# A change to a kernel

A Trainium2 kernel in raw Bass. Each change is traced through the code before it is run; then its result is given, and at the end why.

## The inputs

From the reference program:

~~~python
kernel_name = 'mk_adj_preln_d2_adj_64_abb032'
_drawn_inputs = setup_inputs
def setup_inputs(seed: int = 0):
    np.random.seed(seed)
    _w = jnp.asarray
    def _rec_inputs():
        import jax
        import jax.numpy as jnp
        _gk = jax.random.key(seed)
        x = -0.006082 + 1.001 * jax.random.normal(jax.random.fold_in(_gk, 1), (8192, 64), jnp.float32)
        _a = jax.random.bernoulli(jax.random.fold_in(_gk, 2), 0.000976562, (8192, 8192))
        _a = jnp.logical_or(_a, jnp.swapaxes(_a, -1, -2))
        _a = jnp.logical_or(_a, jnp.eye(8192, dtype=bool))
        adj = _a.astype(jnp.int32)
        return x, adj
    x, adj = _rec_inputs()
    def _L0_gnn_setup():
        import jax, jax.numpy as jnp
        import numpy as np
        ALPHA = 0.2
        NEG_INF = -9000000000000000.0
        key = jax.random.key(seed)
        k1, k2, k3, k4 = jax.random.split(key, 4)
        N, F_IN, F_OUT = (1024, 64, 64)
        h = jax.random.normal(k1, (N, F_IN), dtype=jnp.float32)
        adj = jax.random.randint(k2, (N, N), 0, 2, dtype=jnp.int32)
        lim_W = 1.414 * np.sqrt(6.0 / (F_IN + F_OUT))
        W = jax.random.uniform(k3, (F_IN, F_OUT), minval=-lim_W, maxval=lim_W, dtype=jnp.float32)
        lim_a = 1.414 * np.sqrt(6.0 / (2 * F_OUT + 1))
        a = jax.random.uniform(k4, (2 * F_OUT, 1), minval=-lim_a, maxval=lim_a, dtype=jnp.float32)
        return {'h': h, 'adj': adj, 'W': W, 'a': a}
    _L0_gnn_all = _L0_gnn_setup()
    _L0_gnn_in = {k: v for k, v in _L0_gnn_all.items() if k in ('W', 'a', )}
    del _L0_gnn_all
    def _L1_gnn_setup():
        import jax, jax.numpy as jnp
        import numpy as np
        N = 8192
        F_IN = 64
        F_OUT = 64
        ALPHA = 0.2
        NEG_INF = -9000000000000000.0
        key = jax.random.key(seed)
        k1, k2, k3, k4 = jax.random.split(key, 4)
        h = jax.random.normal(k1, (N, F_IN), dtype=jnp.float32)
        adj = jax.random.randint(k2, (N, N), 0, 2, dtype=jnp.int32)
        W = jax.random.normal(k3, (F_OUT, F_IN), dtype=jnp.float32) * (1.0 / np.sqrt(F_IN))
        a = jax.random.normal(k4, (2 * F_OUT,), dtype=jnp.float32) * (1.0 / np.sqrt(2 * F_OUT))
        return {'h': h, 'adj': adj, 'W': W, 'a': a}
    _L1_gnn_all = _L1_gnn_setup()
    _L1_gnn_in = {k: v for k, v in _L1_gnn_all.items() if k in ('W', 'a', )}
    del _L1_gnn_all
    return {
        "x": x,
        "adj": adj,
        "L0_gnn_W": _L0_gnn_in["W"],
        "L0_gnn_a": _L0_gnn_in["a"],
        "L1_gnn_W": _L1_gnn_in["W"],
        "L1_gnn_a": _L1_gnn_in["a"],
    }
def setup_inputs(seed=0):
    import zlib
    import numpy as np
    out = dict(_drawn_inputs(seed))
    spreads = {}
    factors = {}
    for name, (base, spread) in spreads.items():
        noise = np.random.default_rng([zlib.crc32(name.encode()), seed]).standard_normal(out[name].shape)
        drawn = base * np.exp(spread * noise) if base else spread * noise
        out[name] = jnp.asarray(drawn.astype(out[name].dtype))
    for name, factor in factors.items():
        out[name] = (out[name] * factor).astype(out[name].dtype)
    return out
~~~

## The kernel

This version passes the check below. Parts that the changes do not touch are left out, as marked.

~~~python
from contextlib import ExitStack
import numpy as np
import concourse.bass as bass
from concourse import mybir
ALU = mybir.AluOpType
ACT = mybir.ActivationFunctionType
AX = mybir.AxisListType
F32 = mybir.dt.float32
BF16 = mybir.dt.bfloat16
FP16 = mybir.dt.float16
FP8 = mybir.dt.float8e4
I32 = mybir.dt.int32
U16 = mybir.dt.uint16
U8 = mybir.dt.uint8
P = 128
LEAK = 0.2
EPS = 1e-5
BITS = 16
MARK = 0x40
MARKS = 0x4040
STEEP = 1e20
SPREAD = 12.0
TALL = 16.0
SEED = 2.0 ** -80
FAR = 1e30
ABOVE = 1.0001
def gat2_kernel(nc, x, adj, w0, a0, w1, a1, out):
    N, F = x.shape
    TILES = N // P
    GT = 4
    GROUP = GT * P
    GROUPS = N // GROUP
    GTS = (4, 8)
    LGROUPS = tuple(TILES // gt for gt in GTS)
    CTS = (8, 4)
    CHUNKS = tuple(TILES // ct for ct in CTS)
    UTS = (32, 16)
    UNPACKED = 2
    CPU = 4
    BLOCK = CTS[0] * GTS[0] * P
    LAYER = (0, LGROUPS[0] * CHUNKS[0])
    WPT = P // BITS
    LW = 1024
    LT = LW // P
    STEPS = N // LW
    GSTEPS = GT * STEPS
    PACE = GSTEPS // CHUNKS[0]
    AHEAD = 6 * PACE
    NAT = 8
    STAGES = 8
    OWN_BANKS = 2
    H = F + 1
    PARTS = 2
    PIECE = PARTS * H
    COLS = (0, PIECE, 2 * PIECE, 3 * PIECE)
    TOP = 2.0 ** 14
    QT = TILES // 4
    QB = QT // GT
    SB = 8
    SPLITS = TILES // SB
    TOG = 4
    EARLY = 3
    SPANS = (((0, 4),), ((0, EARLY), (EARLY, 4)))
    TURN = (0, 4)
    PROJ = (2, 6)
    ALL = 2 * GSTEPS
    FINISH = 6
    assert GSTEPS == 2 * GROUPS and NAT == 8 and AHEAD == 24 and STAGES == 8
    assert all(c % TOG == 0 and u == CPU * ct and BLOCK == ct * gt * P
               for c, u, ct, gt in zip(CHUNKS, UTS, CTS, GTS))
    def steps_at(c, limit):
        return [s for s in range(AHEAD + c * PACE, AHEAD + (c + 1) * PACE) if s < limit]
    def words_at(c, limit):
        done = [s + 1 for s in range(AHEAD + (c - 2) * PACE, AHEAD + (c - 1) * PACE) if (s + 1) % STEPS == 0]
        return [d // STEPS - 1 for d in done if d <= limit]
    def own_tiles(L, g, c):
        if L == 1:
            return int(c % 4 != 3 and not (isinstance(g, int) and g == 0 and c < 4))
        return int(c % 2 == 1 or (isinstance(g, int) and g >= GROUPS - 2))
    def own_up_to(L, g, c):
        here = sum(own_tiles(L, g, k) for k in range(c + 1))
        usual = sum(own_tiles(0, 0, k) for k in range(CHUNKS[0]))
        before_last = (GROUPS - 2) * usual
        if L == 1:
            start = before_last + 2 * CHUNKS[0]
            if isinstance(g, int) and g == 0:
                return start + here
            first, each = [sum(own_tiles(1, h, k) for k in range(CHUNKS[1])) for h in range(2)]
            return (g - 1) * each + (start + first + here)
        if isinstance(g, int) and g >= GROUPS - 2:
            return before_last + (g - (GROUPS - 2)) * CHUNKS[0] + here
        return g * usual + here
    def chunk(L, g, c):
        return g * CHUNKS[L] + (LAYER[L] + c)
    def where(L, r, e, side):
        if L == 0:
            return r, e
        q = 2 * r + e
        early = q < 3 * OWN_BANKS
        return q // 3 + (6 if early and side else 0), q % 3
    def last_in_bank(L, r, side):
        bank = where(L, r, 1, side)[0]
        return max(k for k in range(GTS[L]) if bank in (where(L, k, 0, side)[0], where(L, k, 1, side)[0]))
    with ExitStack() as ctx:
        def sb(name, shape, dt):
            return ctx.enter_context(nc.sbuf_tensor(name, shape, dt))
        def sem(name):
            return ctx.enter_context(nc.semaphore(name))
        x1 = nc.dram_tensor("x1_scratch", (N, F), F32)
        s_dram = nc.dram_tensor("s_scratch", (2, N), F32)
        d_dram = nc.dram_tensor("d_scratch", (2, N), F32)
        y_general = nc.dram_tensor("y_general", (2, N, F), F32)
        psum = ctx.enter_context(nc.psum_tensor("psum", [P, 8, 512], F32))
        words = sb("words", [P, TILES, N // BITS], U16)
        parts = (sb("parts_d", [P, TILES, PARTS, H], FP16),
                 sb("parts_g", [P, TILES, PARTS, H], FP16))
        work = sb("work", [P, UNPACKED * CPU * BLOCK], U8)
        toggle = sb("toggle", [P, TOG * BLOCK], U8)
        stream = sb("stream", [P, STAGES + NAT, LW], BF16)
        stage = stream[:, 0:STAGES, :]
        natural = stream[:, STAGES:STAGES + NAT, :]
        s_row0 = sb("s_row", [P, 2, GROUP], F32)
        sums0 = sb("sums", [P, GT, 2 * PARTS, H], F32)
        total0 = sb("total", [P, GT, H], F32)
        x_tile0 = sb("x_tile", [P, GT, F], F32)
        y_tile0 = sb("y_tile", [P, GT, F], F32)
        hneg0 = sb("hneg", [P, GT, F], F32)
        th0 = sb("th", [P, GT, F], F32)
        ex0 = sb("ex", [P, GT, F], F32)
        tmp0 = sb("tmp", [P, GT, F], F32)
        rden0 = sb("rden", [P, GT, 1], F32)
        rden1 = sb("rden1", [P, GTS[1], 1], F32)
        ident = sb("ident", [P, P], F32)
# ... lines 134 to 159 left out
        shift = sb("shift", [P, 4], F32)
        minus_d = sb("minus_d", [P, TILES], F32)
        bits = [work.rearrange("p (s j i) -> p s j i", s=UNPACKED, j=ut) for ut in UTS]
        tog = [toggle.rearrange("p (s j i) -> p s j i", s=TOG, j=ct) for ct in CTS]
        stage_f = stream.rearrange("p s w -> p (s w)").bitcast(F32)
        big = GTS[1]
        at = [0]
        def later(width):
            at[0] += width
            assert at[0] <= (STAGES + NAT) * LW // 2
            return stage_f[:, at[0] - width:at[0]]
        s_row1 = later(2 * big * P).rearrange("p (s i) -> p s i", s=2)
        sums1 = later(big * 2 * PARTS * H).rearrange("p (t k h) -> p t k h", t=big, k=2 * PARTS)
        total1 = later(big * H).rearrange("p (t h) -> p t h", t=big)
        x_tile1, y_tile1, hneg1, th1, ex1, tmp1 = [later(big * F).rearrange("p (t f) -> p t f", t=big) for _ in range(6)]
        s_rows = (s_row0, s_row1)
        sums_of = (sums0, sums1)
        total_of = (total0, total1)
# ... lines 178 to 202 left out
        LC = 8
# ... lines 204 to 232 left out
        std_ready = sem("std_ready")
        turned = sem("turned")
        ht_ready = sem("ht_ready")
        wh_mm = sem("wh_mm")
        s_turn = sem("s_turn")
        s_copied = sem("s_copied")
        s_stored = sem("s_stored")
        factors = sem("factors")
        wh_free = sem("wh_free")
        wsq_ready = sem("wsq_ready")
        wnorm_mm = sem("wnorm_mm")
        wnorm_ready = sem("wnorm_ready")
        tall_ready = sem("tall_ready")
        dmax_part = sem("dmax_part")
        dmax_ready = sem("dmax_ready")
        exp_in = sem("exp_in")
        exp_ready = sem("exp_ready")
        whmean_mm = sem("whmean_mm")
        seed_step = sem("seed_step")
        seed_ready = sem("seed_ready")
        scaled = [sem("scaled_dve"), sem("scaled_pool")]
        hi_ready = [sem("hi_dve"), sem("hi_pool")]
        parts_ready = [sem("parts_dve"), sem("parts_pool")]
        stage_in = [sem(f"stage_in{s}") for s in range(STAGES)]
        conv = sem("conv")
        packed = sem("packed")
        stored = sem("stored")
        row_in = sem("row_in")
        sign_ready = sem("sign_ready")
        signs_dve = sem("signs_dve")
        chunk_used = sem("chunk_used")
        unpacked = sem("unpacked")
        anded = sem("anded")
        masks_ready = sem("masks_ready")
        bank_done = sem("bank_done")
        bank_free = sem("bank_free")
        sums_free = sem("sums_free")
        neg_ready = sem("neg_ready")
        tanh_ready = sem("tanh_ready")
        finish_step = sem("finish_step")
        y_ready = sem("y_ready")
        xt_in = sem("xt_in")
        y_stored = sem("y_stored")
        tail_act = sem("tail_act")
        tail_dve = sem("tail_dve")
        tail_step = sem("tail_step")
        tail_neg = sem("tail_neg")
        tail_tanh = sem("tail_tanh")
        tail_y = sem("tail_y")
        def pair(name):
            return [sem(f"{name}_{l}") for l in range(2)]
        unsafe_ready = sem("unsafe_ready")
        gen_d_turn = pair("gen_d_turn")
        gen_d_copied = pair("gen_d_copied")
        gen_d_stored = pair("gen_d_stored")
        gen_x_in = pair("gen_x_in")
        gen_in = pair("gen_in")
        gen_masked = pair("gen_masked")
        gen_scores = pair("gen_scores")
        gen_probs = pair("gen_probs")
        gen_turned = pair("gen_turned")
# ... lines 294 to 301 left out
        LAST = LGROUPS[1] - 1
        TAIL = GTS[1] // 2
        TAIL_ACT = [q for q in range(2 * GTS[1]) if q // 3 % 2 == 0]
        TAIL_DVE = [q for q in range(2 * GTS[1]) if q // 3 % 2 == 1]
        def tail_sums(q):
            return sums_of[1][:, q // 2, PARTS * (q % 2):PARTS * (q % 2 + 1), :].rearrange("p k h -> p (k h)")
        def tail_factor(q):
            return uv[:, q % 2, LAST * GTS[1] + q // 2:LAST * GTS[1] + q // 2 + 1]
        def tail_row_done(eng, r):
            last = last_in_bank(1, r, 1)
            if last < GTS[1] - 1:
                eng.wait_ge(bank_done, LAST * (GTS[1] - 1) + (LGROUPS[0] * (GTS[0] - 1) + last + 1))
            else:
                eng.wait_ge(chunk_used, chunk(1, LAST, CHUNKS[1] - 1) + (TOG + 1))
        def when_unsafe(eng, L, body):
            eng.wait_ge(unsafe_ready, L + 1)
            flag_value = eng.value_load(unsafe[0:1, L:L + 1], min_val=0, max_val=2)
            with eng.If(flag_value > 0):
                body()
        def settled(eng):
            eng.sem_inc(apart, 1)
        adj_t = adj.rearrange("(r p) (l w) -> r p l w", p=P, w=LW)
# ... lines 324 to 327 left out
        def _(sp):
# ... lines 329 to 333 left out
            def load_x(L, q0, q1):
                src = src_of[L].rearrange("(t p) f -> p t f", p=P)
                for q in range(q0, q1):
                    sp.dma_start(xall[L][:, q * QT:(q + 1) * QT, :], src[:, q * QT:(q + 1) * QT, :]).then_inc(x_in[q], 16)
            def store_s(L):
                sp.wait_ge(s_copied, L + 1)
                sp.dma_start(s_dram[L].rearrange("(t p) -> t p", p=P), s_turned).then_inc(s_stored, 16)
                sp.wait_ge(s_stored, 16 * (L + 1))
            def move(L, g):
                gg = g + L * LGROUPS[0]
                gt = GTS[L]
                src = src_of[L].rearrange("(t p) f -> p t f", p=P)
                dst = dst_of[L].rearrange("(t p) f -> p t f", p=P)
                if not (isinstance(g, int) and gg == 0):
                    sp.wait_ge(finish_step, gg * FINISH)
                settled(sp)
                sp.dma_start(x_tiles[L][:, :, :], src[:, bass.ds(g * gt, gt), :]).then_inc(xt_in, 16)
                sp.wait_ge(y_ready, gg + 1)
# ... lines 352 to 355 left out
            def load_row(L, g):
                gg = g + L * LGROUPS[0]
                rows = GTS[L] * P
                if not (isinstance(g, int) and g + L == 0):
                    sp.wait_ge(row_in, gg * 16)
                into = s_rows[L]
                sp.dma_start(into[:, g % 2, :] if isinstance(g, int) else into[:, bass.ds(g % 2, 1), :].rearrange("p o i -> p (o i)"),
                             s_dram[L:L + 1, bass.ds(g * rows, rows)].to_broadcast((P, rows))).then_inc(row_in, 16)
            def general(L):
                sp.wait_ge(gen_d_copied[L], 1)
# ... lines 366 to 383 left out
            def replace(L, q0, q1, nth):
                rows = slice(q0 * QT * P, q1 * QT * P)
                sp.dma_start(dst_of[L][rows, :], y_general[L][rows, :]).then_inc(gen_fixed[L], 16)
                sp.wait_ge(gen_fixed[L], 16 * nth)
# ... lines 388 to 394 left out
            with sp.Fori(2, GROUPS) as g:
                sp.wait_ge(masks_ready, (g - 1) * CHUNKS[0])
                settled(sp)
                load_row(0, g)
# ... lines 399 to 410 left out
            with sp.Fori(2, LGROUPS[1]) as g:
                sp.wait_ge(masks_ready, (g - 1) * CHUNKS[1] + LAYER[1])
                settled(sp)
                load_row(1, g)
                move(1, g - 2)
            move(1, LGROUPS[1] - 2)
            sp.wait_ge(finish_step, (LGROUPS[0] + LAST) * FINISH)
            sp.dma_start(x_tiles[1][:, :, :], src_of[1].rearrange("(t p) f -> p t f", p=P)[:, LAST * GTS[1]:TILES, :]
                         ).then_inc(xt_in, 16)
            for h in range(2):
                t0 = LAST * GTS[1] + h * TAIL
                sp.wait_ge(tail_y, h + 1)
                sp.dma_start(dst_of[1].rearrange("(t p) f -> p t f", p=P)[:, t0:t0 + TAIL, :],
                             y_tiles[1][:, h * TAIL:(h + 1) * TAIL, :]).then_inc(y_stored, 16)
            sp.wait_ge(y_stored, (LGROUPS[0] + LAST + 2) * 16)
            when_unsafe(sp, 1, lambda: replace(1, 0, 4, 1))
        @block.scalar
        def _(act):
            act.sem_inc(stored, 2)
            act.sem_inc(bank_free, GT)
            def store_words(g, k):
                r = g * GT + k
                act.wait_ge(packed, (r + 1) * STEPS + NAT)
                settled(act)
                nc.scalar.copy(words[:, :, bass.ds(r * WPT, WPT)],
                               psum[:, 4 + k % 2, 0:TILES * WPT].rearrange("p (t w) -> p t w", t=TILES)
                               ).then_inc(stored, 1)
            def square_of(L, q):
                act.wait_ge(centred, 4 * L + q + 1)
                if L == 1 and q >= 2:
                    act.wait_ge(var_sums, 4 * L + q - 1)
                nc.scalar.activation(square[L][q], xall[L][:, q * QT:(q + 1) * QT, :], ACT.Square
                                     ).then_inc(squared, 1)
            def root(L, span):
                q0, q1 = SPANS[L][span]
                t = slice(q0 * QT, q1 * QT)
                act.wait_ge(var_ready, L + span + 1)
                nc.scalar.activation(std[:, t], var[:, t], ACT.Sqrt).then_inc(std_ready, 1)
            def rectify(L, b0, b1):
                for b in range(b0, b1):
                    act.wait_ge(turned, L * GROUPS + b + 1)
                    nc.scalar.activation(ht[:, b % 2, :], psum[:, TURN[L] + b % 2, 0:2 * P], ACT.Relu
                                         ).then_inc(ht_ready, 1)
                    if L == 0 and b % 8 == 7:
                        store_words(0, b // 8)
            def prepare(L):
# ... lines 457 to 464 left out
                def round_off(i):
                    for k in range(2):
                        for e in range(2):
                            act.wait_ge(scaled[e], i * 2 + (L * SPLITS + k + 1))
                            settled(act)
                            nc.scalar.copy(parts[e][:, bass.ds((i * 2 + k) * SB, SB), 0, 0:F],
                                           rest[:, e, k, :, :]).then_inc(hi_ready[e], 1)
# ... lines 472 to 474 left out
                        round_off(i)
                        if i > 0:
                            store_words(0, i + 2)
                else:
                    with act.Fori(0, SPLITS // 2) as i:
                        round_off(i)
            def general(L):
                act.wait_ge(gen_d_turn[L], 1)
                nc.scalar.copy(d_turned, psum[0:TILES, TURN[L] + 1, 0:P]).then_inc(gen_d_copied[L], 1)
                with act.Fori(0, TILES) as r:
                    for c in range(LC):
                        act.wait_ge(gen_scores[L], r * LC + (c + 1))
                        settled(act)
                        nc.scalar.activation(scores[c], scores[c], ACT.Exp, bias=minus_max).then_inc(gen_probs[L], 1)
                    for c in range(LC):
                        act.wait_ge(gen_turned[L], r * LC + (c + 1))
                        act.wait_ge(gen_mm[L], r * LC + (c + 1))
                        settled(act)
                        nc.scalar.copy(probs_t, psum[:, 0:2, :].rearrange("p b (t i) -> p (b t) i", i=P)
                                       ).then_inc(gen_lhs[L], 1)
                    act.wait_ge(gen_neg[L], r + 1)
                    settled(act)
                    nc.scalar.activation(th0[:, 0, :], hneg0[:, 0, :], ACT.Tanh, scale=0.5).then_inc(gen_tanh[L], 1)
                act.wait_ge(gen_y[L], TILES)
            def signs(L, g, c):
                n = chunk(L, g, c)
                act.wait_ge(chunk_used, n + 1)
                row = (s_rows[L][:, g % 2, :] if isinstance(g, int)
                       else s_rows[L][:, bass.ds(g % 2, 1), :].rearrange("p o i -> p (o i)"))
                settled(act)
                for j in range(CTS[L] - own_tiles(L, g, c)):
                    t = c * CTS[L] + j
                    ins = nc.scalar.activation(tog[L][:, c % TOG, j, :], row, ACT.Relu,
                                               scale=STEEP, bias=steep_d[:, t:t + 1])
                ins.then_inc(sign_ready, 1)
            def take_sums(L, g, side):
                gt = GTS[L]
                act.wait_ge(sums_free, g + (L * LGROUPS[0] + 1))
                for r in range(gt):
                    last = last_in_bank(L, r, side)
                    if last < gt - 1:
                        act.wait_ge(bank_done, g * (gt - 1) + (L * LGROUPS[0] * (GTS[0] - 1) + last + 1))
                    else:
                        act.wait_ge(chunk_used, chunk(L, g, CHUNKS[L] - 1) + (TOG + 1))
                    settled(act)
                    for e in range(2):
                        bank, third = where(L, r, e, side)
                        ins = nc.scalar.activation(sums_of[L][:, r, PARTS * e:PARTS * (e + 1), :].rearrange("p k h -> p (k h)"),
                                                   psum[:, bank, COLS[third]:COLS[third + 1]], ACT.Copy,
                                                   scale=uv[:, e, bass.ds(g * GTS[L] + r, 1)])
                    ins.then_inc(bank_free, 1)
            def tanh(L, g):
                act.wait_ge(neg_ready, g + (L * LGROUPS[0] + 1))
                settled(act)
                nc.scalar.activation(th_of[L][:, :, :], hneg_of[L][:, :, :], ACT.Tanh, scale=0.5)
                nc.scalar.activation(ex_of[L][:, :, :], hneg_of[L][:, :, :], ACT.Exp).then_inc(tanh_ready, 1)
            def group(L, g, limit, first, side=0):
                act.wait_ge(row_in, (g + (L * LGROUPS[0] + 1)) * 16)
                for c in range(CHUNKS[L]):
                    signs(L, g, c)
                    if L == 0:
                        for k in words_at(c, limit):
                            store_words(g + 1, k)
                    if not first:
                        if L == 0 and c == 1:
                            take_sums(0, g - 1, 0)
                        if L == 0 and c == 5:
                            tanh(0, g - 1)
                        if L == 1 and c == 2:
                            take_sums(1, g - 1, 1 - side)
                        if L == 1 and c == 13:
                            tanh(1, g - 1)
            act.wait_ge(const_dve, 2)
# ... lines 548 to 554 left out
            group(0, 0, ALL, True)
            with act.Fori(1, GROUPS - 2) as g:
                group(0, g, ALL, False)
            group(0, GROUPS - 2, GSTEPS, False)
# ... lines 559 to 569 left out
            rectify(1, EARLY * QB, GROUPS)
            prepare(1)
            group(1, 0, 0, True)
            with act.Fori(0, LGROUPS[1] // 2 - 1) as h:
                group(1, h * 2 + 1, 0, False, 1)
                group(1, h * 2 + 2, 0, False, 0)
            group(1, LGROUPS[1] - 1, 0, False, 1)
            act.wait_ge(sums_free, LAST + (LGROUPS[0] + 1))
            for q in TAIL_ACT:
                tail_row_done(act, q // 2)
                bank, third = where(1, q // 2, q % 2, 1)
                nc.scalar.activation(tail_sums(q), psum[:, bank, COLS[third]:COLS[third + 1]], ACT.Copy,
                                     scale=tail_factor(q)).then_inc(tail_act, 1)
            for h in range(2):
                rows = slice(h * TAIL, (h + 1) * TAIL)
                act.wait_ge(tail_neg, h + 1)
                nc.scalar.activation(th_of[1][:, rows, :], hneg_of[1][:, rows, :], ACT.Tanh, scale=0.5)
                nc.scalar.activation(ex_of[1][:, rows, :], hneg_of[1][:, rows, :], ACT.Exp).then_inc(tail_tanh, 1)
        @block.gpsimd
        def _(pool):
            nc.gpsimd.memset(ident[:, :], 0.0).then_inc(const_pool, 1)
            pool.wait_ge(const_pool, 1)
            nc.gpsimd.affine_select(out=ident[:, :], in_=ident[:, :], compare_op=ALU.not_equal, fill=1.0, base=0,
                                    pattern=[[-1, P]], channel_multiplier=1).then_inc(const_pool, 1)
            def load_adj(row_tile, first_step, steps=range(STEPS)):
                for s in steps:
                    slot = s % STAGES
                    pool.wait_ge(conv, first_step + (s + 1))
                    pool.dma_start(stage[:, slot, :], adj_t[bass.ds(row_tile, 1), :, s, :].rearrange("r p w -> (r p) w")
                                 ).then_inc(stage_in[slot], 16)
            def reduce_tops(L):
                pool.wait_ge(dmax_part, L + 1)
                nc.gpsimd.partition_all_reduce(top[:, :], tops[:, :], P,
                                               bass.bass_isa.ReduceOp.max).then_inc(dmax_ready, 1)
            pool.wait_ge(x_in[2], 16)
            for r in range(GT - 1):
                load_adj(r, r * STEPS)
            load_adj(GT - 1, (GT - 1) * STEPS, range(0, STEPS // 2))
            reduce_tops(0)
            load_adj(GT - 1, (GT - 1) * STEPS, range(STEPS // 2, STEPS))
            with pool.Fori(GT, TILES) as r:
                load_adj(r, r * STEPS)
            reduce_tops(1)
        @block.vector
        def _(dve):
            dve.sem_inc(conv, STAGES)
            dve.sem_inc(wh_free, 2)
            dve.sem_inc(parts_ready[0], 2)
            dve.sem_inc(parts_ready[1], 2)
            dve.sem_inc(sums_free, 1)
            links = [0]
            def link(ins):
                links[0] += 1
                ins.then_inc(chain, 1)
                dve.wait_ge(chain, links[0])
            def constants():
                nc.vector.memset(ones[:, :], 1.0)
                nc.vector.memset(waug[:, :, :, :], 0.0)
                nc.vector.memset(ones_w[:, :], 1.0)
                nc.vector.memset(seed[:, F:H], SEED)
                nc.vector.memset(seed_w[:, :], 0.0).then_inc(const_dve, 1)
                by_bit = power.rearrange("p (b w e) -> p b w e", b=8, w=WPT)
                for b in range(8):
                    for e in range(2):
                        ins = nc.vector.memset(by_bit[:, b, :, e], float(2 ** (b + 8 * e)))
                link(ins)
                dve.wait_ge(const_pool, 2)
                link(nc.vector.tensor_tensor(hot, ident[:, :], power, ALU.mult))
                link(nc.vector.tensor_reduce(packing_sum, hot.rearrange("p (b w e) -> p w b e", b=8, w=WPT), AX.XY,
                                             ALU.add))
                nc.vector.tensor_copy(pack_w[:, :], packing_sum).then_inc(const_dve, 1)
                dve.wait_ge(const_pe, 1)
                nc.vector.tensor_copy(wcol[:, :, :], psum[0:F, 0, 0:2 * F].rearrange("p (l f) -> p l f", l=2)
# ... lines 643 to 649 left out
            def convert(eights, s):
                dve.wait_ge(stage_in[s % STAGES], (eights + (s // STAGES + 1)) * 16)
                dve.wait_ge(packed, eights * 8 + (s + 1))
                nc.vector.tensor_scalar(natural[:, s % NAT, :], stage[:, s % STAGES, :], 0.0, None,
                                        ALU.is_gt).then_inc(conv, 1)
            def centre(L, q):
                t = slice(q * QT, (q + 1) * QT)
                dve.wait_ge(x_in[q], 16 * (L + 1))
                link(nc.vector.tensor_reduce(mean[:, t], xall[L][:, t, :], AX.X, ALU.add))
                link(nc.vector.tensor_scalar(mean[:, t], mean[:, t], -1.0 / F, None, ALU.mult))
                nc.vector.tensor_tensor(xall[L][:, t, :], xall[L][:, t, :],
                                        mean[:, t].unsqueeze(2).to_broadcast((P, QT, F)),
                                        ALU.add).then_inc(centred, 1)
            def spread_of(L, q):
                t = slice(q * QT, (q + 1) * QT)
                dve.wait_ge(squared, 4 * L + q + 1)
                nc.vector.tensor_reduce(var[:, t], square[L][q], AX.X, ALU.add).then_inc(var_sums, 1)
            def variance(L, span):
                q0, q1 = SPANS[L][span]
                t = slice(q0 * QT, q1 * QT)
                dve.wait_ge(var_sums, 4 * L + q1)
                nc.vector.tensor_scalar(var[:, t], var[:, t], 1.0 / F, EPS, ALU.mult, ALU.add).then_inc(var_ready, 1)
            def invert_std(L, span):
                q0, q1 = SPANS[L][span]
                t = slice(q0 * QT, q1 * QT)
                dve.wait_ge(std_ready, L + span + 1)
                link(nc.vector.reciprocal(rstd[:, t], std[:, t]))
                link(nc.vector.tensor_tensor(newton[:, t], rstd[:, t], rstd[:, t], ALU.mult))
                link(nc.vector.tensor_tensor(newton[:, t], newton[:, t], var[:, t], ALU.mult))
                link(nc.vector.tensor_scalar(newton[:, t], newton[:, t], -0.5, 1.5, ALU.mult, ALU.add))
                link(nc.vector.tensor_tensor(rstd[:, t], rstd[:, t], newton[:, t], ALU.mult))
            def take_wh(L, i):
                for k in range(QB):
# ... lines 683 to 685 left out
                    dve.wait_ge(wh_mm, b + (L * GROUPS + 1))
                    got = psum[:, PROJ[L] + k % 2, 0:GT * (F + 2)].rearrange("p (t f) -> p t f", t=GT)
                    t = bass.ds(b * GT, GT)
                    nc.vector.tensor_tensor(wh[:, t, :], got[:, :, 0:F],
                                            rstd[:, t].unsqueeze(2).to_broadcast((P, GT, F)), ALU.mult)
                    nc.vector.tensor_tensor(sd[:, t, :], got[:, :, F:F + 2],
                                            rstd[:, t].unsqueeze(2).to_broadcast((P, GT, 2)),
                                            ALU.mult).then_inc(wh_free, 1)
            def prepare(L):
                dve.wait_ge(wh_free, 2 + (L + 1) * GROUPS)
                link(nc.vector.tensor_scalar(minus_d[:, :], sd[:, :, 1], -1.0, None, ALU.mult))
                nc.vector.tensor_reduce(tops[:, 0:1], sd[:, :, 1], AX.X, ALU.max)
                nc.vector.tensor_reduce(tops[:, 1:2], minus_d[:, :], AX.X, ALU.max).then_inc(dmax_part, 1)
                if L == 0:
                    for s in range(20, 28):
# ... lines 701 to 778 left out
            GEN_STEPS = 5 * LC + 6 + 3 * LC + LC + 2 + 7
            HALF = LC // 2
            def general(L):
                dve.sem_inc(gen_masked[L], 1)
                with dve.Fori(0, TILES) as r:
                    done = [0]
                    def link(ins, rolled=0):
                        done[0] += 1
                        ins.then_inc(gen_step[L], 1)
                        dve.wait_ge(gen_step[L], rolled + (r * GEN_STEPS + done[0]))
                    def quarter_of(region, c):
                        return region[:, bass.ds(c, 1), :].rearrange("p o j -> p (o j)")
                    for half, region in enumerate((vlow, vhigh)):
                        settled(dve)
                        with dve.Fori(0, HALF) as c:
                            score = quarter_of(region, c)
                            dve.wait_ge(gen_in[L], r * (LC * 32) + (c * 32 + (half * HALF + 1) * 32))
                            link(nc.vector.tensor_scalar(score, adj_chunk, 0, None, ALU.is_gt), c * 5)
                            link(nc.vector.tensor_tensor(masked_d, score, d_row, ALU.mult), c * 5)
                            link(nc.vector.tensor_scalar(score, score, FAR, -FAR, ALU.mult, ALU.add), c * 5)
# ... lines 799 to 809 left out
                    for half, region in enumerate((vlow, vhigh)):
                        settled(dve)
                        with dve.Fori(0, HALF) as c:
                            score = quarter_of(region, c)
                            link(nc.vector.tensor_scalar(score, score, s_cur, None, ALU.add), c * 3)
# ... lines 815 to 818 left out
                    for half, region in enumerate((vlow, vhigh)):
                        settled(dve)
                        with dve.Fori(0, HALF) as c:
                            dve.wait_ge(gen_probs[L], r * LC + (c + half * HALF + 1))
                            link(nc.vector.tensor_reduce(chunk_sum[:, bass.ds(c + half * HALF, 1)], quarter_of(region, c),
# ... lines 824 to 840 left out
            def unpack(L, g, u):
                n = chunk(L, g, (u - 1) * CPU)
                if not (isinstance(g, int) and n <= 0):
                    dve.wait_ge(chunk_used, n + TOG)
                gt, ut = GTS[L], UTS[L]
                half = CPU * BLOCK
                w = words[:, u * ut:(u + 1) * ut, bass.ds(g * (gt * WPT), gt * WPT)].rearrange(
                    "p t (k m) -> p t k m", k=gt)
                b_out = work[:, (u % UNPACKED) * half:(u % UNPACKED + 1) * half].bitcast(U16).rearrange(
                    "p (t k b m) -> p t k b m", t=ut, k=gt, b=8)
                for b in range(8):
                    up = 6 - b
                    ins = nc.vector.tensor_scalar(
                        b_out[:, :, :, b, :], w, abs(up), MARKS,
                        ALU.logical_shift_left if up >= 0 else ALU.logical_shift_right, ALU.bitwise_and)
                ins.then_inc(unpacked, 1)
            def own_signs(L, g, c):
                dve.wait_ge(chunk_used, chunk(L, g, c) + 1)
                dve.wait_ge(row_in, (g + (L * LGROUPS[0] + 1)) * 16)
                row = (s_rows[L][:, g % 2, :] if isinstance(g, int)
                       else s_rows[L][:, bass.ds(g % 2, 1), :].rearrange("p o i -> p (o i)"))
                for j in range(CTS[L] - own_tiles(L, g, c), CTS[L]):
                    t = c * CTS[L] + j
                    ins = nc.vector.tensor_scalar(tog[L][:, c % TOG, j, :], row, minus_d[:, t:t + 1], float(MARK),
                                                  ALU.is_gt, ALU.mult)
                ins.then_inc(signs_dve, 1)
            def masks(L, g, c, between):
                n = chunk(L, g, c)
                edge = bits[L][:, (c // CPU) % UNPACKED, (c % CPU) * CTS[L]:(c % CPU + 1) * CTS[L], :].rearrange(
                    "p j i -> p (j i)").bitcast(I32)
                pos = tog[L][:, c % TOG, :, :].rearrange("p j i -> p (j i)").bitcast(I32)
                if own_tiles(L, g, c):
                    if c == 0:
                        own_signs(L, g, 0)
                    dve.wait_ge(signs_dve, own_up_to(L, g, c))
                between(0)
                dve.wait_ge(sign_ready, n + 1)
                if c % CPU == 0:
                    dve.wait_ge(unpacked, g * (CHUNKS[L] // CPU) + ((LAYER[L] + c) // CPU + 1))
                nc.vector.tensor_tensor(pos, edge, pos, ALU.bitwise_and).then_inc(anded, 1)
                between(1)
                if c + 1 < CHUNKS[L] and own_tiles(L, g, c + 1):
                    own_signs(L, g, c + 1)
                dve.wait_ge(anded, n + 1)
                nc.vector.tensor_tensor(edge, edge, pos, ALU.bitwise_xor).then_inc(masks_ready, 1)
                between(2)
            def finish(L, g, step):
                gg = g + L * LGROUPS[0]
                gt = GTS[L]
                before = gg * FINISH
                parts4, sum1, inv, h, hn = sums_of[L], total_of[L], rden_of[L], tmp_of[L], hneg_of[L]
                if step == 0:
                    dve.wait_ge(bank_free, g * gt + (L * TILES + gt + GT))
                    nc.vector.tensor_tensor(parts4[:, :, 0:2, :], parts4[:, :, 0:2, :], parts4[:, :, 2:4, :],
                                            ALU.add).then_inc(finish_step, 1)
                if step == 1:
                    dve.wait_ge(finish_step, before + 1)
                    nc.vector.tensor_tensor(sum1[:, :, :], parts4[:, :, 0, :], parts4[:, :, 1, :],
                                            ALU.add).then_inc(finish_step, 1)
                if step == 2:
                    dve.wait_ge(finish_step, before + 2)
                    dve.sem_inc(sums_free, 1)
                    nc.vector.reciprocal(inv[:, :, :], sum1[:, :, F:H]).then_inc(finish_step, 1)
                if step == 3:
                    dve.wait_ge(finish_step, before + 3)
                    nc.vector.tensor_tensor(h[:, :, :], sum1[:, :, 0:F], inv[:, :, :].to_broadcast((P, gt, F)),
                                            ALU.mult).then_inc(finish_step, 1)
                if step == 4:
                    dve.wait_ge(finish_step, before + 4)
                    nc.vector.tensor_scalar(hn[:, :, :], h[:, :, :], 0.0, None, ALU.min).then_inc(neg_ready, 1)
                if step == 5:
# ... lines 912 to 918 left out
                if step == 7:
                    dve.wait_ge(finish_step, before + FINISH)
                    if not (isinstance(g, int) and gg == 0):
                        dve.wait_ge(y_stored, gg * 16)
                    nc.vector.tensor_tensor(y_tiles[L][:, :, :], hn[:, :, :], h[:, :, :], ALU.add).then_inc(y_ready, 1)
            tail_order = []
            def tail_rows(h):
                for q in TAIL_DVE:
                    if q // GTS[1] == h:
                        tail_row_done(dve, q // 2)
                        bank, third = where(1, q // 2, q % 2, 1)
                        nc.vector.tensor_scalar(tail_sums(q), psum[:, bank, COLS[third]:COLS[third + 1]], tail_factor(q), None,
                                                ALU.mult).then_inc(tail_dve, 1)
            def tail(h, step):
# ... lines 933 to 935 left out
                def counts(ins):
                    tail_order.append((h, step))
                    ins.then_inc(tail_step, 1)
                def wait_step(k):
                    dve.wait_ge(tail_step, tail_order.index((h, k)) + 1)
                if step == 0:
                    dve.wait_ge(tail_act, sum(q // GTS[1] <= h for q in TAIL_ACT))
                    dve.wait_ge(tail_dve, sum(q // GTS[1] <= h for q in TAIL_DVE))
                    counts(nc.vector.tensor_tensor(parts4[:, :, 0:2, :], parts4[:, :, 0:2, :], parts4[:, :, 2:4, :], ALU.add))
                if step == 1:
# ... lines 946 to 956 left out
                if step == 5:
                    dve.wait_ge(xt_in, (LGROUPS[0] + LGROUPS[1]) * 16)
                    counts(nc.vector.scalar_tensor_tensor(ht1, ht1, 0.0, x_tiles[1][:, rows, :], ALU.max, ALU.add))
                if step == 6:
# ... lines 961 to 963 left out
                if step == 7:
                    wait_step(6)
                    dve.wait_ge(y_stored, (LGROUPS[0] + LAST) * 16)
                    nc.vector.tensor_tensor(y_tiles[1][:, rows, :], hn, ht1, ALU.add).then_inc(tail_y, 1)
            def finish_between(L, g, c, k):
# ... lines 969 to 977 left out
                elif k == 1:
# ... lines 979 to 984 left out
                    if c == 15:
                        finish(1, g, 7)
            def group(L, g, limit, first):
                if L == 0:
                    dve.wait_ge(stored, g * GT + (GT + 2))
                for c in range(CHUNKS[L]):
                    if c % CPU == 0:
                        unpack(L, g, c // CPU)
                    def between(k):
                        if L == 0:
                            for s in steps_at(c, limit)[(0, 1, 2)[k]:(1, 2, PACE)[k]]:
                                convert((g + 1) * (GSTEPS // 8), s)
                        if not first:
                            finish_between(L, g - 1, c, k)
# ... lines 999 to 1044 left out
            with dve.Fori(1, LGROUPS[1]) as g:
                group(1, g, 0, False)
            dve.wait_ge(sums_free, LAST + (LGROUPS[0] + 1))
            tail_rows(0)
            for step in range(2):
# ... lines 1050 to 1060 left out
        def _(pe):
# ... lines 1062 to 1077 left out
            def pack(g, s):
# ... lines 1079 to 1081 left out
                if s % STEPS == 0:
                    pe.wait_ge(stored, g * GT + k + 1)
                settled(pe)
                for j in range(LT):
# ... lines 1086 to 1091 left out
                def turn(b):
                    if b % QB == 0:
                        pe.wait_ge(centred, 4 * L + b // QB + 1)
                    for j in range(GT // 2):
                        t = b * GT + 2 * j
                        ins = nc.tensor.transpose(psum[:, TURN[L] + b % 2, j * P:(j + 1) * P],
                                                  xall[L][:, t:t + 2, :].rearrange("p t f -> p (t f)"), ident[:, :])
                    ins.then_inc(turned, 1)
                def project(b):
                    pe.wait_ge(ht_ready, L * GROUPS + b + 1)
                    pe.wait_ge(wh_free, L * GROUPS + b + 1)
                    for j in range(GT // 2):
                        ins = nc.tensor.matmul(psum[:, PROJ[L] + b % 2, j * 2 * (F + 2):(j + 1) * 2 * (F + 2)],
                                               ht[:, b % 2, j * P:(j + 1) * P],
                                               waug[:, L, :, :].rearrange("p k f -> p (k f)"),
                                               start=True, stop=True)
                    ins.then_inc(wh_mm, 1)
# ... lines 1109 to 1136 left out
            def general(L):
                nc.tensor.transpose(psum[0:TILES, TURN[L] + 1, 0:P], sd[:, :, 1], ident[:, :]).then_inc(gen_d_turn[L], 1)
                pe.sem_inc(gen_mm[L], 1)
                with pe.Fori(0, TILES) as r:
                    for c in range(LC):
# ... lines 1142 to 1153 left out
                        ins.then_inc(gen_mm[L], 1)
            def seed_bank(L, g, r, side):
                for e in range(2):
                    bank, third = where(L, r, e, side)
                    if third == 0:
# ... lines 1159 to 1162 left out
                        else:
                            back = 2 if bank < OWN_BANKS or bank >= 6 else 1
                            pe.wait_ge(bank_free, g * GTS[1] + (TILES + GT - back * GTS[1] + last + 1))
                            width = COLS[min(3, 2 * GTS[1] - 3 * (bank if bank < 6 else bank - 6))]
                        nc.tensor.matmul(psum[:, bank, 0:width], ones_w[:, :], seed_w[:, 0:width],
                                         start=True, stop=False, skip_group_check=True)
            def group(L, g, limit, side=0):
                for c in range(CHUNKS[L]):
                    n = chunk(L, g, c)
# ... lines 1172 to 1176 left out
                    for r in range(GTS[L]):
# ... lines 1178 to 1188 left out
                        if c == CHUNKS[L] - 1 and r < GTS[L] - 1:
                            ins.then_inc(bank_done, 1)
                    ins.then_inc(chunk_used, 1)
                    if L == 0:
                        for s in steps_at(c, limit)[2:]:
# ... lines 1194 to 1211 left out
_INS = ["x", "adj", "L0_gnn_W", "L0_gnn_a", "L1_gnn_W", "L1_gnn_a"]
def kernel(**inputs):
# ... lines 1214 to 1218 left out
    for name in _INS:
        a = np.ascontiguousarray(inputs[name])
        arrays[f"in_{name}_dram"] = a
        args.append(nc.dram_tensor(f"in_{name}_dram", a.shape, _mybir.dt.from_np(a.dtype), kind="ExternalInput").ap())
    args.append(nc.dram_tensor("out_dram", inputs["x"].shape, _mybir.dt.float32, kind="ExternalOutput").ap())
# ... lines 1224 to 1227 left out
~~~

## The check

Each version is built for the chip and then run in the instruction-level simulator with its race detector on. The run must end, and the outputs must be finite and agree with the reference within bounds. A version can fail by a data race, a semaphore race, a deadlock, NaN or inf, wrong values, a read of memory that it has not written, or a refusal by the build. The simulator fills memory that was never written with NaN and refuses most reads of bytes that still belong to an earlier tile.

## Change 1, to the kernel above

~~~diff
--- before.py
+++ after.py
@@ -65,6 +65,7 @@
     PROJ = (2, 6)
     ALL = 2 * GSTEPS
     FINISH = 6
+    SIGN_FROM = 7
     assert GSTEPS == 2 * GROUPS and NAT == 8 and AHEAD == 24 and STAGES == 8
     assert all(c % TOG == 0 and u == CPU * ct and BLOCK == ct * gt * P
                for c, u, ct, gt in zip(CHUNKS, UTS, CTS, GTS))
@@ -76,20 +77,13 @@
     def own_tiles(L, g, c):
         if L == 1:
             return int(c % 4 != 3 and not (isinstance(g, int) and g == 0 and c < 4))
-        return int(c % 2 == 1 or (isinstance(g, int) and g >= GROUPS - 2))
+        return c % 2
+    def pool_tiles(L, c):
+        return int(L == 0 and c % 2 == 0)
     def own_up_to(L, g, c):
         here = sum(own_tiles(L, g, k) for k in range(c + 1))
-        usual = sum(own_tiles(0, 0, k) for k in range(CHUNKS[0]))
-        before_last = (GROUPS - 2) * usual
-        if L == 1:
-            start = before_last + 2 * CHUNKS[0]
-            if isinstance(g, int) and g == 0:
-                return start + here
-            first, each = [sum(own_tiles(1, h, k) for k in range(CHUNKS[1])) for h in range(2)]
-            return (g - 1) * each + (start + first + here)
-        if isinstance(g, int) and g >= GROUPS - 2:
-            return before_last + (g - (GROUPS - 2)) * CHUNKS[0] + here
-        return g * usual + here
+        before = L * LGROUPS[0] * sum(own_tiles(0, 0, k) for k in range(CHUNKS[0]))
+        return g * sum(own_tiles(L, 0, k) for k in range(CHUNKS[L])) + (before + here)
     def chunk(L, g, c):
         return g * CHUNKS[L] + (LAYER[L] + c)
     def where(L, r, e, side):
@@ -260,6 +254,7 @@
         row_in = sem("row_in")
         sign_ready = sem("sign_ready")
         signs_dve = sem("signs_dve")
+        signs_pool = sem("signs_pool")
         chunk_used = sem("chunk_used")
         unpacked = sem("unpacked")
         anded = sem("anded")
@@ -502,7 +497,7 @@
                 row = (s_rows[L][:, g % 2, :] if isinstance(g, int)
                        else s_rows[L][:, bass.ds(g % 2, 1), :].rearrange("p o i -> p (o i)"))
                 settled(act)
-                for j in range(CTS[L] - own_tiles(L, g, c)):
+                for j in range(CTS[L] - own_tiles(L, g, c) - pool_tiles(L, c)):
                     t = c * CTS[L] + j
                     ins = nc.scalar.activation(tog[L][:, c % TOG, j, :], row, ACT.Relu,
                                                scale=STEEP, bias=steep_d[:, t:t + 1])
@@ -597,6 +592,13 @@
                     pool.wait_ge(conv, first_step + (s + 1))
                     pool.dma_start(stage[:, slot, :], adj_t[bass.ds(row_tile, 1), :, s, :].rearrange("r p w -> (r p) w")
                                  ).then_inc(stage_in[slot], 16)
+            def pool_sign(g, side, c):
+                pool.wait_ge(chunk_used, chunk(0, g, c) + 1)
+                pool.wait_ge(row_in, (g + 1) * 16)
+                t = (c + 1) * CTS[0] - 1
+                settled(pool)
+                nc.gpsimd.tensor_scalar(tog[0][:, c % TOG, CTS[0] - 1, :], s_row0[:, side, :], minus_d[:, t:t + 1], float(MARK),
+                                        ALU.is_gt, ALU.mult).then_inc(signs_pool, 1)
             def reduce_tops(L):
                 pool.wait_ge(dmax_part, L + 1)
                 nc.gpsimd.partition_all_reduce(top[:, :], tops[:, :], P,
@@ -607,8 +609,19 @@
             load_adj(GT - 1, (GT - 1) * STEPS, range(0, STEPS // 2))
             reduce_tops(0)
             load_adj(GT - 1, (GT - 1) * STEPS, range(STEPS // 2, STEPS))
-            with pool.Fori(GT, TILES) as r:
+            for r in range(GT, SIGN_FROM):
                 load_adj(r, r * STEPS)
+            with pool.Fori(0, GROUPS // 2 - 1) as h:
+                for p in range(2 * GT):
+                    row_tile = h * (2 * GT) + (SIGN_FROM + p)
+                    first_step = h * (2 * GT * STEPS) + (SIGN_FROM + p) * STEPS
+                    load_adj(row_tile, first_step, range(0, STEPS // 2))
+                    pool_sign(h * 2 + p // GT, p // GT, 2 * (p % GT))
+                    load_adj(row_tile, first_step, range(STEPS // 2, STEPS))
+            load_adj(TILES - 1, (TILES - 1) * STEPS)
+            for g in range(GROUPS - 2, GROUPS):
+                for j in range(GT):
+                    pool_sign(g, g % 2, 2 * j)
             reduce_tops(1)
         @block.vector
         def _(dve):
@@ -874,6 +887,8 @@
                         own_signs(L, g, 0)
                     dve.wait_ge(signs_dve, own_up_to(L, g, c))
                 between(0)
+                if pool_tiles(L, c):
+                    dve.wait_ge(signs_pool, g * (CHUNKS[0] // 2) + (c // 2 + 1))
                 dve.wait_ge(sign_ready, n + 1)
                 if c % CPU == 0:
                     dve.wait_ge(unpacked, g * (CHUNKS[L] // CPU) + ((LAYER[L] + c) // CPU + 1))
~~~

### Trace

1. Diff, in order.
   - `SIGN_FROM = 7` is a new constant.
   - `own_tiles` for layer 0 becomes `c % 2`. `pool_tiles` is new: 1 for even layer-0 chunks. `own_up_to`, the wait value on `signs_dve`, is rewritten.
   - A semaphore `signs_pool` is added.
   - ACT `signs` loops over fewer tiles of `tog`.
   - `pool_sign` is new: it reads `s_row0` and `minus_d`, writes the last tile of a `tog[0]` slot and increments `signs_pool`.
   - The Pool load loop is rebuilt, with `pool_sign` calls inserted.
   - DVE `masks` gains a wait on `signs_pool`.

2. Constants: TILES 64, GROUPS 16, LGROUPS (16, 8), CTS (8, 4), CHUNKS (8, 16), STEPS 8, GSTEPS 32, PACE 4, AHEAD 24, TOG 4.

3. Who fills each `tog` tile in layer 0?
   - Even c: ACT takes `range(8 - 0 - 1)`, tiles 0..6, and Pool takes tile 7.
   - Odd c: ACT takes 0..6 and DVE takes `range(7, 8)`.
   - Groups 14 and 15 follow the same split. In layer 1 `pool_tiles` is 0, so ACT is as before.
   - Every tile has exactly one writer.

4. Is `pool_sign` legal and fed? All operands are SBUF, fp32 inputs with a `[P, 1]` fp32 scalar, and a uint8 output holding 0 or 64; no PSUM is touched. The tile index `t = (c + 1) * 8 - 1` gives 7 for c=0 and 55 for c=6, equal to `c * 8 + 7`. `minus_d` is written under `link` before the `dmax_part` increment, and Pool passes `reduce_tops(0)`, which waits on `dmax_part`, before any `pool_sign`. `s_row0` is covered by `row_in >= (g + 1) * 16`, and side `p // GT` equals g % 2 because g = 2h + p // 4.

5. Can the inputs be overwritten under Pool? `load_row(0, g)` waits for `masks_ready >= (g - 1) * 8`, so all masks of group g-2 are done. Each even mask follows the `signs_pool` wait. `minus_d` of layer 1 is written by DVE after all layer-0 masks. Both close. The `tog` slot is reused only after `chunk_used >= n + 1`, the same guard ACT uses.

6. `signs_pool` counts: four per group. The wait is `g * 4 + (c // 2 + 1)`: g=0 c=0 gives 1, g=13 c=6 gives 56, g=15 c=6 gives 64. Pool issues h=0..6 with four signs for each of two groups, 56 in all, then 8 more: 64. They match.

7. Does the Pool order deadlock?
   - A load of step k waits `conv >= k + 1` with 8 given at the start, so it needs k - 7 conversions.
   - Before group 0 c=0, steps 0..55 are due to be converted by `AHEAD` = 24. Row 7's first half, steps 56..59, needs at most 52. Then comes the c=0 sign.
   - Before c=2, row 8's first half (64..67) needs 60; c=0 and c=1 bring conversions to 64. DVE's `between(0)` in c=2 converts step 64, which is loaded before that sign.
   - Generally the loads before sign c reach step 56 + 4c + 3 in group 0, one chunk's worth.
   - Last: row 62 is the final tile of h=6; row 63 needs at most 504 conversions, which group 13 c=7 completes; then groups 14 and 15 sign with no loads left.
   - A Pool block on `chunk_used` needs only chunk n-4 used, which is behind DVE. No cycle appears in the printed lines; parts of `prepare` and `pack` are left out.

8. Load coverage: rows 0..6 static, 7 + 8h + p for h=0..6 gives 7..62, then 63. Each row is loaded once, so the `stage_in` order is kept.

9. `own_up_to` for layer 0: `own_tiles(0, 0, k)` sums to 4 over eight chunks, so the value is 4g + here. At g=15, c=7: 60 + 4 = 64, which equals the increments. This closes.

10. `own_up_to` for layer 1: does `g * sum(own_tiles(L, 0, k) ...)` match the increments? The retained line is `return int(c % 4 != 3 and not (isinstance(g, int) and g == 0 and c < 4))`. With g = 0 it drops chunks 0..2, so the sum is 12 - 3 = 9. The rolled groups `dve.Fori(1, LGROUPS[1])` pass a symbolic g, so each issues 12 `signs_dve` increments.
    - g=0: before 64, here up to 9, total 73. Formula agrees.
    - g=1: start 73; formula 9 + 64 = 73. Agrees.
    - g=2: actual start 73 + 12 = 85; formula 18 + 64 = 82. Short by 3.
    - g=7: actual start 73 + 72 = 145; formula 63 + 64 = 127. Short by 18.
    The removed code kept `first` (9) and `each` (12) apart.

11. What does the short wait guard? In `masks(1, 2, 0)`, `own_signs(1, g, 0)` writes `tog[1][:, 0, 3, :]` and raises `signs_dve` from 85 to 86. Then `dve.wait_ge(signs_dve, own_up_to(L, g, c))` asks for 64 + 18 + 1 = 83, already met by group 1. The following AND reads all of `pos`, tile 3 included.

12. Does another wait order that DVE write before the DVE read? `sign_ready` comes from ACT's own tiles. `unpacked` is raised by `unpack`, issued before `masks` and so before `own_signs`. `chunk_used` and `row_in` are waited on ahead of the write. `anded` belongs to the AND itself. `finish_between` is partly left out, yet it would have to contain a wait on an op later than the sign for every chunk. For c=0 and 1, `own_signs(c + 1)` is followed by `dve.wait_ge(anded, n + 1)`, which names an AND issued before the sign; the XOR then raises `masks_ready`, which the printed DVE lines do not wait on.

13. Is same-engine order enough? The Trainium skill's VectorE page states that the DRAIN does not make a same-engine read-after-write safe and measures stale tails without a semaphore. It also says one intervening op removed the staleness in that measurement, but at c=0 no printed op need lie between sign and AND. The write and read are therefore unordered.

14. Is it a semaphore race instead? All increments of `signs_dve` come from one engine in one order; the threshold is simply too low. The consequence is a memory access without order.

15. Weighing: layer 0 and the new Pool path close on counts. From layer-1 group 2 on, the AND over `tog[1]` is not ordered behind DVE's own sign write, on every schedule as far as the waits go. Wrong values could follow only where timing lets stale bytes through, so the forecast is a data race on `tog`.

Verdict before the run: it fails with a data race (chance of passing: 5 in 100).

### Result

The version failed with a data race.

~~~text
RaceCondition: Single-core race (core 0)
READ(toggle) without proper synchronization with prior op WRITE(toggle) which is DVE instruction #1665, but this READ is only synchronized with DVE instructions through #1664.
Prior Instruction I-5368 : DVE TensorScalarPtr out=[dt.uint8@toggle_set+3072:[[16384, 128], [1, 1024]]] in=[dt.float32@stream_set:R[DVE_tmp_5375][[8192, 128], [1, 1024]], dt.float32@minus_d_set+3:[[64, 128], [1, 1]], 64] op0=AluOpType.is_gt reverse0=False op1=AluOpType.mult reverse1=False apply_transpose=False is_tensor_scalar_addr=False is_scalar_tensor_tensor=False is_tensor_tensor_scan=False negate_second_output=False  update:S[signs_dve]++1
Current Instruction I-5388 : DVE TensorTensor wait:S[unpacked]>=R[DVE_tmp_5385] out=[dt.int32@toggle_set:[[4096, 128], [1, 1024]]] in=[dt.int32@work_set:[[8192, 128], [1, 1024]], dt.int32@toggle_set:[[4096, 128], [1, 1024]]] op=AluOpType.bitwise_and  update:S[anded]++1
~~~

## Trying a fix

Step 10 found it. The message's WRITE is the sign at toggle+3072 with bias minus_d+3, tile 3 of chunk 0, which raises signs_dve. Its READ is the AND, synchronized through #1664, not #1665. own_up_to must count 9 for layer-1 group 0 and 12 for each later group.

~~~diff
--- before.py
+++ after.py
@@ -84,4 +84,7 @@
         here = sum(own_tiles(L, g, k) for k in range(c + 1))
         before = L * LGROUPS[0] * sum(own_tiles(0, 0, k) for k in range(CHUNKS[0]))
+        if L == 1 and not (isinstance(g, int) and g == 0):
+            first, each = [sum(own_tiles(1, h, k) for k in range(CHUNKS[1])) for h in range(2)]
+            return (g - 1) * each + (before + first + here)
         return g * sum(own_tiles(L, 0, k) for k in range(CHUNKS[L])) + (before + here)
     def chunk(L, g, c):
~~~

Group 2, chunk 0 now waits for 64 + 9 + 12 + 1 = 86, the value its own sign raises; group 7 ends at 157, equal to all increments. No wait exceeds what has been issued, so no deadlock arises. Layer 0 and the Pool signs keep their counts. The remaining risk is a later layer-1 fault that this race hid, but the change leaves the rest of that layer alone. Chance of passing: 92 in 100.

The patched version passed the check.

The pass confirms that the exact `signs_dve` counts remove the race and that the check finds no second fault behind it; the patched version was not run on a chip. The patch cures the fault: each wait covers the sign that its AND reads and asks for no more. It gives up no part of the change. The first try's "bias" is the DVE op's scalar operand; only ACT's sign takes a bias.

## Why change 1 failed

The rule comes from the message: a read needs synchronization covering the earlier write (a wait or an explicit drain), same engine included. The Trainium skill's VectorE page agrees that program order alone does not make this safe. Before the change, `own_up_to` protected these lines by keeping `first` and `each` apart, so each wait named the last sign issued for its chunk.

Chip harm is unclear: the page measured stale tails read at once, while this AND reaches tile 3 last.

The trace in hindsight. Steps 10 and 11 decided it, and their counts hold on recount.

Step 12 is false in "issued before `masks` and so before `own_signs`" as a general claim. It holds at c = 0. For c = 4, 8 and 12, `own_signs(L, g, c + 1)` runs inside the previous chunk's `masks`, ahead of `unpack`, so the `unpacked` wait names a later DVE op. Step 15's unqualified "the AND over `tog[1]`" inherits this.

Step 5's order of the layer-1 `minus_d` write rests on left-out lines, as do parts of steps 7 and 12. The failing run settles step 12's doubt at c = 0: nothing unseen covered the sign. The patched version's pass bears out the closed counts of layer 0 and the Pool signs in the simulator.

To carry over. When a wait count for a rolled loop is rewritten as group index times a per-group sum, check that the sampled group issues as many increments as the others; recount at the second rolled trip, since the first may agree.
